# Re-timing of the hand-made schedule: key and gate products interleaved with the input groups, and the recurrent-gate groups, transposes, mixing and scan chain moved

A Trainium2 kernel in Tile, reviewed for correctness before it was run.

## The reference

~~~python
import numpy as np
import jax
import jax.numpy as jnp
def _softmax(x, axis=-1):
    return jax.nn.softmax(x, axis=axis)
def _gelu(x):
    return jax.nn.gelu(x, approximate=True)
def _silu(x):
    return jax.nn.silu(x)
def _sigmoid(x):
    return jax.nn.sigmoid(x)
def _layernorm(x, axis=-1, eps=1e-05):
    m = jnp.mean(x, axis=axis, keepdims=True)
    v = jnp.var(x, axis=axis, keepdims=True)
    return (x - m) / jnp.sqrt(v + eps)
def _scatter_add(tgt, idx, src, axis=0):
    return tgt.at[idx].add(src)
def _segment_sum(src, seg, n):
    return jax.ops.segment_sum(src, seg, n)
kernel_name = 'mk_prb_d1_jaxref_r4_004917'
def setup_inputs(seed: int=0):
    np.random.seed(seed)
    _w = jnp.asarray
    def _L0_attn_setup():
        import jax, jax.numpy as jnp
        from jax import lax
        import numpy as np
        DIM = 256
        HID = 384
        K = 4
        C_CONST = 8.0
        def _hawk_forward(x, Wg, Wi, conv_w, conv_b, lru_Wi, lru_bi, lru_Wg, lru_bg, lam, Wo):
            H = Wg.shape[0]
            k = conv_w.shape[-1]
            gate = jnp.einsum('bsd,hd->bsh', x, Wg)
            u = jnp.einsum('bsd,hd->bsh', x, Wi)
            y = lax.conv_general_dilated(u.transpose(0, 2, 1), conv_w, window_strides=(1,), padding=[(k - 1, 0)], dimension_numbers=('NCH', 'OIH', 'NCH'), feature_group_count=H) + conv_b[None, :, None]
            y = y.transpose(0, 2, 1)
            ig = jax.nn.sigmoid(jnp.einsum('bsh,gh->bsg', y, lru_Wi) + lru_bi)
            rg = jax.nn.sigmoid(jnp.einsum('bsh,gh->bsg', y, lru_Wg) + lru_bg)
            alpha = jnp.exp(-C_CONST * jax.nn.softplus(lam) * rg)
            beta = jnp.sqrt(1.0 - alpha ** 2 + 1e-06)
            xbeta = beta * ig * y
            def combine(c1, c2):
                a1, b1 = c1
                a2, b2 = c2
                return (a1 * a2, a2 * b1 + b2)
            _, h = lax.associative_scan(combine, (alpha, xbeta), axis=1)
            return jnp.einsum('bsh,dh->bsd', jax.nn.gelu(gate, approximate=False) * h, Wo)
        key = jax.random.key(seed)
        ks = jax.random.split(key, 12)
        d, h = (DIM, HID)
        x = jax.random.normal(ks[0], (4, 1024, d), dtype=jnp.float32)
        Wg = jax.random.normal(ks[1], (h, d), dtype=jnp.float32) * d ** (-0.5)
        Wi = jax.random.normal(ks[2], (h, d), dtype=jnp.float32) * d ** (-0.5)
        conv_w = jax.random.normal(ks[3], (h, 1, K), dtype=jnp.float32) * (1.0 / K) ** 0.5
        conv_b = jax.random.normal(ks[4], (h,), dtype=jnp.float32) * 0.02
        lru_Wi = jax.random.normal(ks[5], (h, h), dtype=jnp.float32) * h ** (-0.5)
        lru_bi = jnp.zeros((h,), dtype=jnp.float32)
        lru_Wg = jax.random.normal(ks[6], (h, h), dtype=jnp.float32) * h ** (-0.5)
        lru_bg = jnp.zeros((h,), dtype=jnp.float32)
        lam = jnp.linspace(-4.323, -9.0, h, dtype=jnp.float32)
        Wo = jax.random.normal(ks[7], (d, h), dtype=jnp.float32) * h ** (-0.5)
        return {'x': x, 'Wg': Wg, 'Wi': Wi, 'conv_w': conv_w, 'conv_b': conv_b, 'lru_Wi': lru_Wi, 'lru_bi': lru_bi, 'lru_Wg': lru_Wg, 'lru_bg': lru_bg, 'lam': lam, 'Wo': Wo}
    _L0_attn_in = _L0_attn_setup()
    def _L0_ffn_setup():
        import jax, jax.numpy as jnp
        import numpy as np
        DIM = 256
        def _reference_tuple_inner(x, W_r, W_k, W_v, mu_r, mu_k):
            B, T, C = x.shape
            x_prev = jnp.concatenate([jnp.zeros((B, 1, C), x.dtype), x[:, :-1, :]], axis=1)
            xr = mu_r * x + (1.0 - mu_r) * x_prev
            xk = mu_k * x + (1.0 - mu_k) * x_prev
            r = jax.nn.sigmoid(jnp.einsum('btc,dc->btd', xr, W_r))
            k = jnp.einsum('btc,dc->btd', xk, W_k)
            k_act = jnp.square(jax.nn.relu(k))
            out = r * jnp.einsum('btc,dc->btd', k_act, W_v)
            new_state = x[:, -1, :]
            return (out, new_state)
        key = jax.random.key(seed)
        ks = jax.random.split(key, 6)
        B, T, C = (8, 512, DIM)
        x = jax.random.normal(ks[0], (B, T, C), dtype=jnp.float32)
        s = 1.0 / np.sqrt(C)
        W_r = jax.random.uniform(ks[1], (C, C), jnp.float32, -s, s)
        W_k = jax.random.uniform(ks[2], (C, C), jnp.float32, -s, s)
        W_v = jax.random.uniform(ks[3], (C, C), jnp.float32, -s, s)
        mu_r = jax.random.uniform(ks[4], (C,), jnp.float32)
        mu_k = jax.random.uniform(ks[5], (C,), jnp.float32)
        return {'x': x, 'W_r': W_r, 'W_k': W_k, 'W_v': W_v, 'mu_r': mu_r, 'mu_k': mu_k}
    _L0_ffn_in = _L0_ffn_setup()
    _d = {'L0_attn_x': _L0_attn_in['x'], 'L0_attn_Wg': _L0_attn_in['Wg'], 'L0_attn_Wi': _L0_attn_in['Wi'], 'L0_attn_conv_w': _L0_attn_in['conv_w'], 'L0_attn_conv_b': _L0_attn_in['conv_b'], 'L0_attn_lru_Wi': _L0_attn_in['lru_Wi'], 'L0_attn_lru_bi': _L0_attn_in['lru_bi'], 'L0_attn_lru_Wg': _L0_attn_in['lru_Wg'], 'L0_attn_lru_bg': _L0_attn_in['lru_bg'], 'L0_attn_lam': _L0_attn_in['lam'], 'L0_attn_Wo': _L0_attn_in['Wo'], 'L0_ffn_W_r': _L0_ffn_in['W_r'], 'L0_ffn_W_k': _L0_ffn_in['W_k'], 'L0_ffn_W_v': _L0_ffn_in['W_v'], 'L0_ffn_mu_r': _L0_ffn_in['mu_r'], 'L0_ffn_mu_k': _L0_ffn_in['mu_k']}
    _x0 = _d['L0_attn_x']
    _d['L0_attn_x'] = jax.random.normal(jax.random.fold_in(jax.random.key(seed), 1), (8, 1024, 256), dtype=_x0.dtype)
    del _x0
    return _d
def reference(L0_attn_x, L0_attn_Wg, L0_attn_Wi, L0_attn_conv_w, L0_attn_conv_b, L0_attn_lru_Wi, L0_attn_lru_bi, L0_attn_lru_Wg, L0_attn_lru_bg, L0_attn_lam, L0_attn_Wo, L0_ffn_W_r, L0_ffn_W_k, L0_ffn_W_v, L0_ffn_mu_r, L0_ffn_mu_k):
    def _L0_attn_ref(x, Wg, Wi, conv_w, conv_b, lru_Wi, lru_bi, lru_Wg, lru_bg, lam, Wo):
        import jax, jax.numpy as jnp
        from jax import lax
        import numpy as np
        DIM = 256
        HID = 384
        K = 4
        C_CONST = 8.0
        def _hawk_forward(x, Wg, Wi, conv_w, conv_b, lru_Wi, lru_bi, lru_Wg, lru_bg, lam, Wo):
            H = Wg.shape[0]
            k = conv_w.shape[-1]
            gate = jnp.einsum('bsd,hd->bsh', x, Wg)
            u = jnp.einsum('bsd,hd->bsh', x, Wi)
            y = lax.conv_general_dilated(u.transpose(0, 2, 1), conv_w, window_strides=(1,), padding=[(k - 1, 0)], dimension_numbers=('NCH', 'OIH', 'NCH'), feature_group_count=H) + conv_b[None, :, None]
            y = y.transpose(0, 2, 1)
            ig = jax.nn.sigmoid(jnp.einsum('bsh,gh->bsg', y, lru_Wi) + lru_bi)
            rg = jax.nn.sigmoid(jnp.einsum('bsh,gh->bsg', y, lru_Wg) + lru_bg)
            alpha = jnp.exp(-C_CONST * jax.nn.softplus(lam) * rg)
            beta = jnp.sqrt(1.0 - alpha ** 2 + 1e-06)
            xbeta = beta * ig * y
            def combine(c1, c2):
                a1, b1 = c1
                a2, b2 = c2
                return (a1 * a2, a2 * b1 + b2)
            _, h = lax.associative_scan(combine, (alpha, xbeta), axis=1)
            return jnp.einsum('bsh,dh->bsd', jax.nn.gelu(gate, approximate=False) * h, Wo)
        return _hawk_forward(x, Wg, Wi, conv_w, conv_b, lru_Wi, lru_bi, lru_Wg, lru_bg, lam, Wo)
    def _L0_ffn_ref(x, W_r, W_k, W_v, mu_r, mu_k):
        import jax, jax.numpy as jnp
        import numpy as np
        DIM = 256
        def _reference_tuple_inner(x, W_r, W_k, W_v, mu_r, mu_k):
            B, T, C = x.shape
            x_prev = jnp.concatenate([jnp.zeros((B, 1, C), x.dtype), x[:, :-1, :]], axis=1)
            xr = mu_r * x + (1.0 - mu_r) * x_prev
            xk = mu_k * x + (1.0 - mu_k) * x_prev
            r = jax.nn.sigmoid(jnp.einsum('btc,dc->btd', xr, W_r))
            k = jnp.einsum('btc,dc->btd', xk, W_k)
            k_act = jnp.square(jax.nn.relu(k))
            out = r * jnp.einsum('btc,dc->btd', k_act, W_v)
            new_state = x[:, -1, :]
            return (out, new_state)
        return _reference_tuple_inner(x, W_r, W_k, W_v, mu_r, mu_k)[0]
    x = L0_attn_x
    xn = _layernorm(x, axis=-1)
    x = x + _L0_attn_ref(xn, L0_attn_Wg, L0_attn_Wi, L0_attn_conv_w, L0_attn_conv_b, L0_attn_lru_Wi, L0_attn_lru_bi, L0_attn_lru_Wg, L0_attn_lru_bg, L0_attn_lam, L0_attn_Wo) + _L0_ffn_ref(xn, L0_ffn_W_r, L0_ffn_W_k, L0_ffn_W_v, L0_ffn_mu_r, L0_ffn_mu_k)
    return x
_drawn_inputs = setup_inputs
def setup_inputs(seed=0):
    import zlib
    import numpy as np
    out = dict(_drawn_inputs(seed))
    spreads = {'L0_attn_lru_bi': (0.0, 0.662), 'L0_attn_lru_bg': (0.0, 0.8)}
    factors = {'L0_ffn_W_r': 3.364, 'L0_ffn_mu_r': 6.77}
    for name, (base, spread) in spreads.items():
        noise = np.random.default_rng([zlib.crc32(name.encode()), seed]).standard_normal(out[name].shape)
        drawn = base * np.exp(spread * noise) if base else spread * noise
        out[name] = jnp.asarray(drawn.astype(out[name].dtype))
    for name, factor in factors.items():
        out[name] = (out[name] * factor).astype(out[name].dtype)
    return out
~~~

## The kernel before

This version passed the check below.

~~~python
from contextlib import ExitStack
import concourse.bass as bass
import concourse.tile as tile
from concourse import mybir
from concourse._compat import with_exitstack
from concourse.masks import make_identity
F32 = mybir.dt.float32
AF = mybir.ActivationFunctionType
ALU = mybir.AluOpType
P = 128
NT = 512
K = 4
LN_EPS = 1e-5
BETA_EPS = 1e-6
HC = 3
DC = 2
COL_CONV_W = 0
COL_CONV_B = COL_CONV_W + K * HC
COL_BI = COL_CONV_B + HC
COL_BG = COL_BI + HC
COL_LAM = COL_BG + HC
COL_MU_R = COL_LAM + HC
COL_MU_K = COL_MU_R + DC
COLS = COL_MU_K + DC
@with_exitstack
def kernel_body(
    ctx: ExitStack,
    tc: tile.TileContext,
    x: bass.AP,
    params: bass.AP,
    w_g: bass.AP,
    w_i: bass.AP,
    lru_wi: bass.AP,
    lru_wg: bass.AP,
    w_o: bass.AP,
    w_r: bass.AP,
    w_k: bass.AP,
    w_v: bass.AP,
    out: bass.AP,
):
    nc = tc.nc
    B, S, D = x.shape
    TT = S // P
    HALVES = [slice(h * NT, (h + 1) * NT) for h in range(2)]
    assert S == 2 * NT
    const = ctx.enter_context(tc.tile_pool(name="const", bufs=1))
    psum = ctx.enter_context(tc.tile_pool(name="psum", bufs=1, space=bass.MemoryType.PSUM))
    def fixed(name, shape, dtype=F32):
        return const.tile([P] + shape, dtype, tag=name, name=name)
    weights, sums = {}, {}
    par = fixed("par", [COLS])
    half_b = fixed("half_b", [2 * HC])
    mu_rest = fixed("mu_rest", [2 * DC])
    ident = fixed("ident", [P])
    ln_eps = fixed("ln_eps", [1])
    beta_eps = fixed("beta_eps", [1])
    xs = [fixed(f"x{n}", [TT, D]) for n in range(2)]
    ress = [fixed(f"res{n}", [TT, D]) for n in range(2)]
    mvs = [fixed(f"mv{n}", [TT, nc.vector.BN_AGGR_DIM]) for n in range(3)]
    st = fixed("st", [TT, nc.vector.BN_STATS_DIM])
    stds = [fixed(f"std{n}", [TT]) for n in range(2)]
    xnT = fixed("xnT", [DC, S + 1])
    mixes = {"k": fixed("xk", [DC, S]), "r": fixed("xr", [DC, S])}
    u = fixed("u", [HC, S + K - 1])
    y = fixed("y", [HC, S])
    gs = [fixed(f"g{n}", [HC, S]) for n in range(2)]
    tr, ti, q = fixed("tr", [HC, S]), fixed("ti", [HC, S]), fixed("q", [HC, S])
    xsum = fixed("xsum", [4, NT])
    ysum = fixed("ysum", [4, NT])
    tf = xsum.rearrange("p a b -> p (a b)").rearrange("p (t d) -> p t d", d=D)
    def key_home(s):
        home = ysum.rearrange("p a b -> p (a b)") if s < B - 1 else xs[0].rearrange("p t d -> p (t d)")
        return home.rearrange("p (c s) -> p c s", s=S)
    fives = [fixed(f"five{n}", [NT]) for n in range(3)]
    banks = [psum.tile([P, NT], F32, tag=f"bank{n}", name=f"bank{n}") for n in range(8)]
    warm = fives[0].bitcast(mybir.dt.bfloat16)[:, 0:NT]
    free = list(range(8))
    five_next = [0]
    def take():
        return free.pop(0)
    def give(b):
        free.append(b)
    def column(c):
        return par[:, c : c + 1]
    def load_weight(engine, name, src):
        weights[name] = fixed(f"w_{name}", list(src.shape)[1:])
        engine.dma_start(weights[name], src)
    def decay_rate():
        lam = par[:, COL_LAM : COL_LAM + HC]
        e, z, z2, s, sp, rate = (fixed(f"sp_{n}", [HC]) for n in ("e", "z", "z2", "s", "sp", "rate"))
        nc.scalar.activation(e, lam, AF.Abs)
        nc.scalar.activation(e, e, AF.Exp, scale=-1.0)
        nc.vector.tensor_scalar(z, e, 2.0, None, ALU.add)
        nc.vector.reciprocal(z, z)
        nc.vector.tensor_tensor(z, z, e, ALU.mult)
        nc.vector.tensor_tensor(z2, z, z, ALU.mult)
        nc.vector.tensor_scalar(s, z2, 1.0 / 19.0, None, ALU.mult)
        for n in range(17, 1, -2):
            nc.vector.scalar_tensor_tensor(s, s, 1.0 / n, z2, ALU.add, ALU.mult)
        nc.vector.scalar_tensor_tensor(s, s, 1.0, z, ALU.add, ALU.mult)
        nc.vector.tensor_scalar(sp, lam, 0.0, None, ALU.max)
        nc.vector.scalar_tensor_tensor(sp, s, 2.0, sp, ALU.mult, ALU.add)
        nc.vector.tensor_scalar(rate, sp, -4.0, None, ALU.mult)
        return rate
    U_GROUPS = [(("i", 0), ("i", 1)), (("i", 2), ("g", 0)), (("g", 1), ("g", 2))]
    L_GROUPS = [(("lg", 0), ("lg", 1)), (("lg", 2), ("li", 0)), (("li", 1), ("li", 2))]
    def block(row, c):
        w, m = row
        return weights[w][:, c, m * P : (m + 1) * P]
    def weight_sums(engine, group):
        top, low = group
        s = fixed(f"s_{top[0]}{top[1]}", [4, P])
        engine.tensor_tensor(s[:, 0, :], block(low, 0), block(low, 1), ALU.add)
        engine.tensor_tensor(s[:, 2, :], block(top, 0), block(low, 0), ALU.subtract)
        engine.tensor_tensor(s[:, 1, :], s[:, 0, :], block(top, 0), ALU.subtract)
        engine.tensor_tensor(s[:, 3, :], block(top, 1), s[:, 1, :], ALU.subtract)
        sums[group] = s
    def token_sums(dst, b11, b12, b21, b22, pair=None):
        nc.gpsimd.tensor_tensor(dst[:, 0, :], b12, b11, ALU.subtract)
        nc.gpsimd.tensor_tensor(dst[:, 2, :], b22, dst[:, 0, :], ALU.subtract)
        nc.gpsimd.tensor_tensor(dst[:, 1, :], b22, b12, ALU.subtract)
        nc.gpsimd.tensor_tensor(dst[:, 3, :], b21, dst[:, 2, :], ALU.subtract)
    def product(b, lhsT, rhs, start=False):
        nc.tensor.matmul(banks[b], lhsT, rhs, start=start, stop=True, skip_group_check=True)
    steps = []
    clock = [0.0]
    end_of = {}
    def at(t, f, *args):
        steps.append((t, len(steps), f, args))
    def pe(name, length, f, *args):
        at(clock[0], f, *args)
        clock[0] += length
        end_of[name] = clock[0]
    def now():
        return clock[0]
    class Group:
        def __init__(self, name, group, chunk, tsum, out, third=None):
            self.name, self.group, self.chunk, self.tsum = name, group, chunk, tsum
            self.out, self.third = out, third
            self.bank = {}
        def step(self, n):
            top, low = self.group
            S, T, chunk, third = sums.get(self.group), self.tsum, self.chunk, self.third
            bank = self.bank
            extra = 1 if third else 0
            def s1():
                bank["A"], bank["C"] = take(), take()
                product(bank["A"], block(top, 0), chunk(0, 0), start=True)
                product(bank["C"], sums[self.group][:, 0, :], T[:, 0, :], start=True)
            def seed():
                bank["B"] = take()
                nc.scalar.copy(banks[bank["B"]], banks[bank["A"]])
            def five():
                self.five = fives[five_next[0] % 3]
                five_next[0] += 1
                nc.scalar.copy(self.five, banks[bank["C"]])
            def s2():
                product(bank["A"], block(top, 1), chunk(1, 0))
                if third:
                    product(bank["A"], block(top, 2), third(0))
                product(bank["B"], sums[self.group][:, 1, :], T[:, 2, :])
            def fork_c():
                nc.vector.tensor_tensor(banks[bank["C"]], banks[bank["B"]], self.five, ALU.add)
            def s3():
                product(bank["B"], sums[self.group][:, 2, :], T[:, 1, :])
                product(bank["C"], sums[self.group][:, 3, :], chunk(1, 1))
                if third:
                    product(bank["C"], block(top, 2), third(1))
            def fork_d():
                if third:
                    bank["D"] = take()
                    d = banks[bank["D"]]
                else:
                    d = self.out(1, 1, None)
                nc.vector.tensor_tensor(d, banks[bank["B"]], self.five, ALU.add)
            def s4():
                product(bank["B"], block(low, 1), T[:, 3, :])
                if third:
                    product(bank["B"], block(low, 2), third(0))
            def s5():
                product(bank["D"], block(low, 2), third(1))
            def evict(key, r, h):
                self.out(r, h, banks[bank[key]])
                give(bank[key])
            t = now()
            if n == 1:
                pe(f"{self.name}.1", 2, s1)
                at(t + 1.1, seed)
                at(t + 2.1, five)
            elif n == 2:
                pe(f"{self.name}.2", 2 + extra, s2)
                at(t + 1.1 + extra, evict, "A", 0, 0)
                at(now() + 0.1, fork_c)
                self.after_c = now() + 0.1
            elif n == 3:
                assert t > self.after_c
                pe(f"{self.name}.3", 2 + extra, s3)
                at(t + 1.1, fork_d)
                self.after_d = t + 1.1
                at(now() + 0.1, evict, "C", 0, 1)
                if not third:
                    at(t + 2.0, self.out, 1, 1, "sbuf")
            elif n == 4:
                assert t > self.after_d
                pe(f"{self.name}.4", 1 + extra, s4)
                at(now() + 0.1, evict, "B", 1, 0)
            else:
                assert t > self.after_d
                pe(f"{self.name}.5", 1, s5)
                at(now() + 0.1, evict, "D", 1, 1)
    def u_out(s):
        g = gs[s % 2]
        def place(gi, r, h, src):
            w, m = U_GROUPS[gi][r]
            if w == "i":
                dst = u[:, m, K - 1 + h * NT : K - 1 + (h + 1) * NT]
                if src is None:
                    return dst
                if not isinstance(src, str):
                    nc.scalar.copy(dst, src)
            else:
                dst = g[:, m, HALVES[h]]
                if src is None:
                    return dst
                nc.scalar.activation(dst, dst if isinstance(src, str) else src, AF.Gelu)
        return place
    def l_out(gi, r, h, src):
        w, m = L_GROUPS[gi][r]
        dst, b = (tr, HC) if w == "lg" else (ti, 0)
        nc.scalar.activation(
            dst[:, m, HALVES[h]], src, AF.Tanh, bias=half_b[:, b + m : b + m + 1], scale=0.5
        )
    def u_group(s, gi):
        place = u_out(s)
        return Group(
            f"u{gi}_{s}",
            U_GROUPS[gi],
            lambda c, h: xnT[:, c, 1 + h * NT : 1 + (h + 1) * NT],
            xsum,
            lambda r, h, src: place(gi, r, h, src),
        )
    def l_group(s, gi):
        return Group(
            f"l{gi}_{s}",
            L_GROUPS[gi],
            lambda c, h: y[:, c, HALVES[h]],
            ysum,
            lambda r, h, src: l_out(gi, r, h, src),
            third=lambda h: y[:, 2, HALVES[h]],
        )
    def load(s, t, n):
        nc.sync.dma_start(
            xs[s % 2][:, t : t + n, :],
            x[s, t * P : (t + n) * P, :].rearrange("(t p) d -> p t d", p=P),
        )
    def load_again(s):
        nc.sync.dma_start(ress[s % 2], x[s].rearrange("(t p) d -> p t d", p=P))
    def stats(s, t, n):
        for a in range(t, t + n):
            nc.vector.bn_stats(st[:, a, :], xs[s % 2][:, a, :])
        for a in range(t, t + n):
            nc.vector.bn_aggr(mvs[s % 3][:, a, :], st[:, a, :])
    def deviation(s, t=0, n=TT):
        nc.scalar.activation(
            stds[s % 2][:, t : t + n], mvs[s % 3][:, t : t + n, 1], AF.Sqrt, bias=ln_eps
        )
    def inverse(s, t, n):
        r, m = stds[s % 2][:, t : t + n], mvs[s % 3][:, t : t + n, 0]
        nc.vector.reciprocal(r, r)
        nc.vector.scalar_tensor_tensor(m, m, -1.0, r, ALU.mult, ALU.mult)
    def normalize(s, t, n, engine=None):
        for a in range(t, t + n):
            xa = xs[s % 2][:, a, :]
            r, m = stds[s % 2][:, a : a + 1], mvs[s % 3][:, a, 0:1]
            if engine is nc.vector:
                nc.vector.tensor_scalar(xa, xa, r, m, ALU.mult, ALU.add)
            else:
                nc.scalar.activation(xa, xa, AF.Identity, bias=m, scale=r)
    def transposes(s, c, h):
        b = take()
        for t in range(4):
            nc.tensor.matmul(
                banks[b][:, t * P : (t + 1) * P],
                xs[s % 2][:, 4 * h + t, c * P : (c + 1) * P],
                ident,
                is_transpose=True,
                start=(t == 0),
                stop=True,
                skip_group_check=True,
            )
        tbank[s, c, h] = b
    tbank = {}
    def put_transposed(s, c, h):
        b = tbank.pop((s, c, h))
        nc.scalar.copy(xnT[:, c, 1 + h * NT : 1 + (h + 1) * NT], banks[b])
        give(b)
    def x_sums():
        def half(c, h):
            return xnT[:, c, 1 + h * NT : 1 + (h + 1) * NT]
        token_sums(xsum, half(0, 0), half(0, 1), half(1, 0), half(1, 1))
    def y_sums():
        def half(c, h):
            return y[:, c, HALVES[h]]
        token_sums(ysum, half(0, 0), half(0, 1), half(1, 0), half(1, 1))
    MU = {"k": COL_MU_K, "r": COL_MU_R}
    def mix_before(which, c):
        n = MU[which] - COL_MU_R + c
        nc.scalar.activation(
            mixes[which][:, c, :], xnT[:, c, 0:S], AF.Copy, scale=mu_rest[:, n : n + 1]
        )
    def mix(which, c):
        dst = mixes[which][:, c, :]
        nc.vector.scalar_tensor_tensor(
            dst, xnT[:, c, 1 : S + 1], column(MU[which] + c), dst, ALU.mult, ALU.add
        )
    def key(m, h):
        b = take()
        for c in range(DC):
            product(b, block(("k", m), c), mixes["k"][:, c, HALVES[h]], start=(c == 0))
        kbank[m, h] = b
    kbank = {}
    def key_relu(s, m, h):
        ka = key_home(s)
        b = kbank.pop((m, h))
        nc.scalar.activation(ka[:, m, HALVES[h]], banks[b], AF.Relu)
        give(b)
    def key_square(s, h):
        ka = key_home(s)
        nc.scalar.activation(ka[:, :, HALVES[h]], ka[:, :, HALVES[h]], AF.Square)
    def by_token(w, lhs, t, chunks):
        b = take()
        for j in range(2):
            for c in range(chunks):
                nc.tensor.matmul(
                    banks[b][:, j * D : (j + 1) * D],
                    lhs[:, c, (t + j) * P : (t + j + 1) * P],
                    weights[w][:, c, :],
                    start=(j == 0 and c == 0),
                    stop=True,
                    skip_group_check=True,
                )
        return b
    token_bank = {}
    def two_tiles(b):
        return banks[b].rearrange("p (j d) -> p j d", j=2)
    def r_product(t):
        token_bank["r", t] = by_token("r", mixes["r"], t, DC)
    def r_tanh(t):
        b = token_bank.pop(("r", t))
        nc.scalar.activation(tf[:, t : t + 2, :], two_tiles(b), AF.Tanh, scale=0.5)
        give(b)
    def v_product(s, t):
        token_bank["v", t] = by_token("v", key_home(s), t, DC)
    def value(t):
        b = token_bank.pop(("v", t))
        o = tf[:, t : t + 2, :]
        nc.vector.scalar_tensor_tensor(o, o, 1.0, two_tiles(b), ALU.add, ALU.mult)
        give(b)
    def add_value(s, h):
        o = ress[s % 2][:, 4 * h : 4 * h + 4, :]
        nc.vector.scalar_tensor_tensor(o, tf[:, 4 * h : 4 * h + 4, :], 0.5, o, ALU.mult, ALU.add)
    def o_product(s, t):
        token_bank["o", t] = by_token("o", gs[s % 2], t, HC)
    def add_hawk(s, t, pieces=1):
        b = token_bank.pop(("o", t))
        n = 2 // pieces
        for j in range(0, 2, n):
            o = ress[s % 2][:, t + j : t + j + n, :]
            nc.vector.tensor_tensor(o, o, two_tiles(b)[:, j : j + n, :], ALU.add)
            rows = out_rows(s, t + j, n)
            nc.sync.dma_start(rows, o)
        give(b)
    def out_rows(s, t, n):
        return out[s, t * P : (t + n) * P, :].rearrange("(t p) d -> p t d", p=P)
    def conv_first(m):
        nc.scalar.activation(
            y[:, m, :],
            u[:, m, 0:S],
            AF.Identity,
            bias=column(COL_CONV_B + m),
            scale=column(COL_CONV_W + m),
        )
    def conv_rest(m, k):
        nc.vector.scalar_tensor_tensor(
            y[:, m, :],
            u[:, m, k : k + S],
            column(COL_CONV_W + k * HC + m),
            y[:, m, :],
            ALU.mult,
            ALU.add,
        )
    def decay(m):
        r = rate[:, m : m + 1]
        nc.scalar.activation(tr[:, m, :], tr[:, m, :], AF.Exp, bias=r, scale=r)
    def decay_square(m):
        nc.scalar.activation(q[:, m, :], tr[:, m, :], AF.Square)
    def decay_rest(m):
        nc.vector.tensor_scalar(q[:, m, :], q[:, m, :], -1.0, 1.0, ALU.mult, ALU.add)
    def beta(m):
        nc.scalar.activation(q[:, m, :], q[:, m, :], AF.Sqrt, bias=beta_eps)
    def gated_input(m, p=slice(0, S)):
        nc.vector.scalar_tensor_tensor(ti[:, m, p], ti[:, m, p], 1.0, y[:, m, p], ALU.add, ALU.mult)
    def scaled_input(m, p=slice(0, S)):
        nc.vector.scalar_tensor_tensor(ti[:, m, p], ti[:, m, p], 0.5, q[:, m, p], ALU.mult, ALU.mult)
    def recur(m, p=slice(0, S)):
        before = 0.0 if p.start == 0 else q[:, m, p.start - 1 : p.start]
        nc.vector.tensor_tensor_scan(q[:, m, p], tr[:, m, p], ti[:, m, p], before, ALU.mult, ALU.add)
    def gated_state(s, m, p=slice(0, S)):
        g = gs[s % 2]
        nc.vector.tensor_tensor(g[:, m, p], g[:, m, p], q[:, m, p], ALU.mult)
    def tp(s):
        for h in range(2):
            for c in range(DC):
                pe(f"t{c}{h}_{s}", 0.5, transposes, s, c, h)
                at(now() + 0.1, put_transposed, s, c, h)
    def keys(s, h, m):
        pe(f"k{m}{h}_{s}", 2, key, m, h)
        at(now() + 0.1, key_relu, s, m, h)
        if m == 1:
            at(now() + 0.7, key_square, s, h)
    def gates(s, t):
        pe(f"r{t}_{s}", 2, r_product, t)
        at(now() + 0.1, r_tanh, t)
    def values(s, t):
        pe(f"v{t}_{s}", 2, v_product, s, t)
        at(now() + 0.1, value, t)
        if t % 4 == 2:
            at(now() + 0.6, add_value, s, t // 4)
    def outs(s, t, pieces=1):
        pe(f"o{t}_{s}", 3, o_product, s, t)
        at(now() + 0.1, add_hawk, s, t, pieces)
    def mixing(act, dve):
        for n, (which, c) in enumerate((w, c) for w in "kr" for c in range(DC)):
            at(act + 1.3 * n, mix_before, which, c)
            at(dve + 1.6 * n, mix, which, c)
    def chain(s, b):
        if s + 2 < B:
            at(b + 7.2, deviation, s + 2)
            at(b + 26, inverse, s + 2, 0, TT)
        for m in range(HC):
            at(b + [7.3, 8.5, 10.5][m], beta, m)
            at(b + [0.5, 1.7, 7.5][m], gated_input, m)
            at(b + [9, 14.5, 20][m], scaled_input, m)
            for h in range(2):
                at(b + [10.5, 16, 21.5][m] + 1.5 * h, recur, m, HALVES[h])
            at(b + [13.3, 18.8, 24.3][m], gated_state, s, m)
    def convolution(act, dve):
        for m in range(HC):
            at(act + 3 * m, conv_first, m)
            for k in range(1, K):
                at(dve + 4.5 * m + 1.5 * (k - 1), conv_rest, m, k)
    def decays(b):
        for m in range(HC):
            at(b + [0.3, 0.4, 3.4][m], decay, m)
            at(b + [4, 5.2, 6.2][m], decay_square, m)
            at(b + [5.5, 6.5, 9][m], decay_rest, m)
    with tc.manual_schedule():
        nc.vector.memset(warm, 0.0)
        nc.gpsimd.memset(ln_eps, LN_EPS)
        nc.gpsimd.memset(beta_eps, BETA_EPS)
        make_identity(nc, ident)
        for t in range(0, TT, 2):
            load(0, t, 2)
            if t == 2:
                load_weight(nc.scalar, "i", w_i)
                nc.scalar.dma_start(par, params)
                nc.scalar.preload_act_table(AF.Sqrt)
        load_weight(nc.sync, "g", w_g)
        load_weight(nc.sync, "k", w_k)
        load_weight(nc.sync, "r", w_r)
        load_weight(nc.sync, "lg", lru_wg)
        load_weight(nc.sync, "li", lru_wi)
        load(1, 0, TT)
        load_weight(nc.sync, "v", w_v)
        load_weight(nc.sync, "o", w_o)
        nc.gpsimd.memset(xnT[:, :, 0:1], 0.0)
        nc.gpsimd.memset(u[:, :, 0 : K - 1], 0.0)
        for n in range(16):
            nc.tensor.matmul(banks[n % 8], warm[:, 0:P], warm, start=True, stop=True)
        for t in range(0, TT, 2):
            stats(0, t, 2)
            deviation(0, t, 2)
            inverse(0, t, 2)
            normalize(0, t, 1, nc.vector)
            normalize(0, t + 1, 1)
        for g in U_GROUPS:
            weight_sums(nc.gpsimd, g)
        clock[0] = -3.0
        tp(0)
        at(-0.5, x_sums)
        nc.vector.tensor_scalar(half_b, par[:, COL_BI : COL_BG + HC], 0.5, None, ALU.mult)
        nc.vector.tensor_scalar(
            mu_rest, par[:, COL_MU_R : COL_MU_K + DC], -1.0, 1.0, ALU.mult, ALU.add
        )
        mixing(1.0, 4.5)
        clock[0] = 0.0
        rate = None
        lgs = {}
        for s in range(B):
            b = now()
            first, last = s == 0, s == B - 1
            us = [u_group(s, n) for n in range(3)]
            ls = [l_group(s, n) for n in range(3)]
            before = lgs.get(s - 1)
            us[0].step(1)
            if before:
                before.step(4)
            us[0].step(2)
            if before:
                before.step(5)
                chain(s - 1, b)
            us[1].step(1)
            us[0].step(3)
            us[1].step(2)
            us[0].step(4)
            us[2].step(1)
            us[1].step(3)
            us[2].step(2)
            us[1].step(4)
            keys(s, 0, 0)
            us[2].step(3)
            keys(s, 0, 1)
            us[2].step(4)
            keys(s, 1, 0)
            keys(s, 1, 1)
            at(b + 30, load_again, s)
            convolution(b + (12 if first else 20), b + (15.2 if first else 27.5))
            if first:
                at(b + 24, stats, 1, 0, TT)
                at(b + 30, deviation, 1)
                at(b + 31, inverse, 1, 0, TT)
            if not last:
                for t in range(TT):
                    at(b + (35 if first else 41) + t, normalize, s + 1, t, 1)
                for t in range(0, TT, 2):
                    gates(s, t)
                for t in range(0, TT, 2):
                    values(s, t)
                at(now() - 0.1, y_sums)
                if not first:
                    for t in range(0, TT - 2, 2):
                        outs(s - 1, t)
                tp(s + 1)
                if s + 2 < B:
                    if first:
                        at(b + 10, load, s + 2, 0, TT)
                    if s + 3 < B:
                        at(now() + 1, load, s + 3, 0, TT)
                    at(now() + 18, stats, s + 2, 0, 4)
                    at(now() + 22, stats, s + 2, 4, 4)
                at(now() + 2, x_sums)
                mixing(now() + 2, now() + 9)
                ls[0].step(1)
                if not first:
                    outs(s - 1, TT - 2)
                ls[0].step(2)
                ls[1].step(1)
                ls[0].step(3)
                ls[1].step(2)
                ls[0].step(4)
                ls[2].step(1)
                ls[0].step(5)
                decays(now())
                ls[1].step(3)
                ls[2].step(2)
                ls[1].step(4)
                ls[1].step(5)
                ls[2].step(3)
                lgs[s] = ls[2]
            else:
                gates(s, 0)
                for t in range(0, TT, 2):
                    values_at = None
                    outs(s - 1, t)
                at(now() - 6, y_sums)
                ls[0].step(1)
                gates(s, 2)
                ls[0].step(2)
                ls[1].step(1)
                ls[0].step(3)
                ls[1].step(2)
                ls[0].step(4)
                ls[2].step(1)
                ls[0].step(5)
                ls[1].step(3)
                decays(now())
                ls[2].step(2)
                ls[1].step(4)
                ls[1].step(5)
                ls[2].step(3)
                gates(s, 4)
                ls[2].step(4)
                ls[2].step(5)
                e = now()
                at(e - 7, gated_input, 0)
                for m in range(HC):
                    at(e + [0.3, 1, 2][m], beta, m)
                    if m:
                        at(e + 0.3 + m / 10, gated_input, m, slice(0, NT))
                for h in range(2):
                    for m in range(HC):
                        if m and h:
                            at(e + 5 + m, gated_input, m, slice(NT, S))
                        at(e + 1 + 4 * h + m, scaled_input, m, HALVES[h])
                        at(e + 1.1 + 4 * h + m, recur, m, HALVES[h])
                        at(e + 1.2 + 4 * h + m, gated_state, s, m, HALVES[h])
                gates(s, 6)
                for t in range(0, TT, 2):
                    values(s, t)
                for t in range(0, TT, 2):
                    outs(s, t, 2)
        def constants():
            nonlocal rate
            rate = decay_rate()
        at(31.0, constants)
        for n, g in enumerate(L_GROUPS):
            at(20.0 + n, weight_sums, nc.gpsimd, g)
        for _, _, f, args in sorted(steps, key=lambda e: e[:2]):
            f(*args)
_OUTS = [((8, 1024, 256), "float32")]
def kernel(**inputs):
    import numpy as _np
    import concourse.bacc as _bacc
    import concourse.tile as _tile
    from concourse import mybir as _mybir
    from concourse.bass_utils import run_bass_kernel_spmd as _run
    given = {k: _np.asarray(v) for k, v in inputs.items()}
    def transposed(w):
        w = w.T
        return _np.ascontiguousarray(w.reshape(-1, P, w.shape[1]).transpose(1, 0, 2))
    def columns(v):
        return v.reshape(-1, P).T
    attn = {k[len("L0_attn_") :]: v for k, v in given.items() if k.startswith("L0_attn_")}
    ffn = {k[len("L0_ffn_") :]: v for k, v in given.items() if k.startswith("L0_ffn_")}
    params = _np.concatenate(
        [columns(attn["conv_w"][:, 0, k]) for k in range(K)]
        + [columns(attn[n]) for n in ("conv_b", "lru_bi", "lru_bg", "lam")]
        + [columns(ffn[n]) for n in ("mu_r", "mu_k")],
        axis=1,
    )
    laid = {
        "x": attn["x"],
        "params": params,
        "w_g": transposed(attn["Wg"]),
        "w_i": transposed(attn["Wi"]),
        "lru_wi": transposed(attn["lru_Wi"]),
        "lru_wg": transposed(attn["lru_Wg"]),
        "w_o": transposed(attn["Wo"]),
        "w_r": transposed(ffn["W_r"]),
        "w_k": transposed(ffn["W_k"]),
        "w_v": transposed(ffn["W_v"]),
    }
    nc = _bacc.Bacc("TRN2", target_bir_lowering=False, num_devices=1)
    arrays, args = {}, []
    for name, a in laid.items():
        a = _np.ascontiguousarray(a)
        arrays[f"in_{name}_dram"] = a
        args.append(nc.dram_tensor(f"in_{name}_dram", a.shape, _mybir.dt.from_np(a.dtype), kind="ExternalInput").ap())
    for i, (shape, dtype) in enumerate(_OUTS):
        dt = _mybir.dt.from_np(_np.dtype(dtype))
        args.append(nc.dram_tensor(f"out_{i}_dram", shape, dt, kind="ExternalOutput").ap())
    with _tile.TileContext(nc) as tc:
        kernel_body(tc, *args)
    r = _run(nc, [arrays], core_ids=[0])
    got = tuple(r.results[0][f"out_{i}_dram"] for i in range(len(_OUTS)))
    return got[0]
~~~

## The change

The change fills TensorE's waiting time between the steps of the fast-multiplication groups. Key products, and the first two gate products, move in between the steps of the `U_GROUPS`. The transposes of the next batch move in between the steps of the `L_GROUPS`. The VectorE scan chain is packed closer, with `gated_state` moved behind all scans, and the VectorE part of the mixing and the statistics of batch `s + 2` start sooner after the transposes. The arithmetic stays the same; only the times handed to `at` and the order of the `pe` calls differ.

~~~diff
--- before.py
+++ after.py
@@ -439,12 +439,12 @@
             at(b + 26, inverse, s + 2, 0, TT)
         for m in range(HC):
             at(b + [7.3, 8.5, 10.5][m], beta, m)
             at(b + [0.5, 1.7, 7.5][m], gated_input, m)
-            at(b + [9, 14.5, 20][m], scaled_input, m)
+            at(b + [9, 13, 17.5][m], scaled_input, m)
             for h in range(2):
-                at(b + [10.5, 16, 21.5][m] + 1.5 * h, recur, m, HALVES[h])
-            at(b + [13.3, 18.8, 24.3][m], gated_state, s, m)
+                at(b + [10.3, 14.4, 19][m] + 1.5 * h, recur, m, HALVES[h])
+            at(b + [23, 24.5, 26][m], gated_state, s, m)
     def convolution(act, dve):
         for m in range(HC):
             at(act + 3 * m, conv_first, m)
             for k in range(1, K):
@@ -509,73 +509,75 @@
             if before:
                 before.step(5)
                 chain(s - 1, b)
             us[1].step(1)
+            keys(s, 0, 0)
             us[0].step(3)
             us[1].step(2)
+            keys(s, 0, 1)
             us[0].step(4)
             us[2].step(1)
             us[1].step(3)
+            keys(s, 1, 0)
             us[2].step(2)
             us[1].step(4)
-            keys(s, 0, 0)
+            keys(s, 1, 1)
             us[2].step(3)
-            keys(s, 0, 1)
+            gates(s, 0)
+            gates(s, 2)
             us[2].step(4)
-            keys(s, 1, 0)
-            keys(s, 1, 1)
             at(b + 30, load_again, s)
-            convolution(b + (12 if first else 20), b + (15.2 if first else 27.5))
+            convolution(b + (12 if first else 22), b + (15.2 if first else 28))
             if first:
                 at(b + 24, stats, 1, 0, TT)
                 at(b + 30, deviation, 1)
                 at(b + 31, inverse, 1, 0, TT)
             if not last:
                 for t in range(TT):
                     at(b + (35 if first else 41) + t, normalize, s + 1, t, 1)
-                for t in range(0, TT, 2):
-                    gates(s, t)
+                gates(s, 4)
+                gates(s, 6)
                 for t in range(0, TT, 2):
                     values(s, t)
                 at(now() - 0.1, y_sums)
                 if not first:
-                    for t in range(0, TT - 2, 2):
-                        outs(s - 1, t)
+                    outs(s - 1, 0)
+                    outs(s - 1, 2)
+                ls[0].step(1)
+                if not first:
+                    outs(s - 1, 4)
+                ls[0].step(2)
+                ls[1].step(1)
                 tp(s + 1)
                 if s + 2 < B:
                     if first:
                         at(b + 10, load, s + 2, 0, TT)
                     if s + 3 < B:
                         at(now() + 1, load, s + 3, 0, TT)
-                    at(now() + 18, stats, s + 2, 0, 4)
-                    at(now() + 22, stats, s + 2, 4, 4)
-                at(now() + 2, x_sums)
-                mixing(now() + 2, now() + 9)
-                ls[0].step(1)
+                    at(now() + 14, stats, s + 2, 0, 4)
+                    at(now() + 18, stats, s + 2, 4, 4)
+                at(now() + 1.5, x_sums)
+                mixing(now() + 2, now() + 5)
+                ls[0].step(3)
                 if not first:
-                    outs(s - 1, TT - 2)
-                ls[0].step(2)
-                ls[1].step(1)
-                ls[0].step(3)
+                    outs(s - 1, 6)
+                ls[0].step(4)
                 ls[1].step(2)
-                ls[0].step(4)
-                ls[2].step(1)
                 ls[0].step(5)
                 decays(now())
+                ls[2].step(1)
                 ls[1].step(3)
                 ls[2].step(2)
                 ls[1].step(4)
                 ls[1].step(5)
                 ls[2].step(3)
                 lgs[s] = ls[2]
             else:
-                gates(s, 0)
                 for t in range(0, TT, 2):
-                    values_at = None
                     outs(s - 1, t)
                 at(now() - 6, y_sums)
                 ls[0].step(1)
-                gates(s, 2)
+                gates(s, 4)
                 ls[0].step(2)
                 ls[1].step(1)
                 ls[0].step(3)
                 ls[1].step(2)
@@ -587,9 +589,9 @@
                 ls[2].step(2)
                 ls[1].step(4)
                 ls[1].step(5)
                 ls[2].step(3)
-                gates(s, 4)
+                gates(s, 6)
                 ls[2].step(4)
                 ls[2].step(5)
                 e = now()
                 at(e - 7, gated_input, 0)
@@ -603,9 +605,8 @@
                             at(e + 5 + m, gated_input, m, slice(NT, S))
                         at(e + 1 + 4 * h + m, scaled_input, m, HALVES[h])
                         at(e + 1.1 + 4 * h + m, recur, m, HALVES[h])
                         at(e + 1.2 + 4 * h + m, gated_state, s, m, HALVES[h])
-                gates(s, 6)
                 for t in range(0, TT, 2):
                     values(s, t)
                 for t in range(0, TT, 2):
                     outs(s, t, 2)
~~~

## The check

The check is the build for the chip, then a run in the instruction-level simulator with its race detector on. The run must end, and the outputs must be finite and agree with the reference within bounds. The ways it can end:

A. it passes
B. a data race: two accesses to the same memory (SBUF, PSUM or DRAM) that nothing orders, a PSUM bank conflict among them
C. a semaphore race: a wait that different increments can meet, or an increment or clear that is not ordered with a wait and can change what the wait sees
D. deadlock or hang: instructions wait on each other for ever, whether the build finds the cycle, the simulator stops, or the run times out
E. NaN or inf turns up in an output or on the way
F. wrong values: finite, but they differ from the reference by more than the check allows
G. a read of memory that was never written or still holds another tile's data, or an access out of bounds
H. the build refuses the kernel: no space, an operand or instruction that the hardware rules do not allow, or a check of the builder such as low-precision accumulation
I. the chip stops the program with an error

## The review, before the run

All steps are sorted by time and then emitted, and Tile orders accesses by emission order. Semaphores are therefore not the risk. The risk is a reader whose time is now below its writer's, because Tile will keep that wrong order faithfully.

**Trip 0, PE clock after the change.**
- us0.1 0–2, us0.2 2–4, us1.1 4–6, key(0,0) 6–8, us0.3 8–10, us1.2 10–12
- key 12–14, us0.4 14–15, us2.1 15–17, us1.3 17–19

**Convolution in trip 0 (least trusted).** `convolution(b + (12 if first else 22), ...)` keeps 12 for the first trip, so `conv_first` runs at 12, 15 and 18.
- `conv_first(1)` reads `u[:, 1, 0:S]`. The first half of that row comes from bank B of us0, by `at(now() + 0.1, evict, "B", 1, 0)`, at 15.1. The old schedule had it at 11.1. The read at 15.0 is emitted first.
- `conv_first(2)` at 18 reads `u[:, 2, 0:S]`. Its second half is evicted from bank C of us1 at 19.1, against 15.1 before.
- Only the three pad columns of `u` were memset, so columns 3–514 of row 1 and 515 onwards of row 2 were never written in trip 0. The simulator holds NaN there.
- `conv_rest` accumulates onto `y`, so the NaN stays. Through `y_sums`, the lru products, the scan and `o_product` it reaches the output of batch 0.

Later trips are safe here. `conv_first` is at b+22, 25 and 28, and the last writes to those rows are at b+13.1, 18.1 and 22.1.

**Decays, trips 0–6.** `decays(now())` now precedes `ls[2].step(1)`, which takes 2, and then `ls[1].step(3)`, which takes 3.
- `decay(2)` is at d+3.4, while the eviction that writes `tr[:, 2, HALVES[1]]` is at d+5.1. It was d+3.1 before.
- The exponential works on old contents, unwritten in trip 0, and the tanh then overwrites its result. The square and scan use tanh in place of the decay. This alone would give wrong values.

**Mixing in trip 0.** `mixing(1.0, 4.5)` puts `mix("k", 1)` at 6.1, while `key(0, 0)` now reads that chunk at 6.0. The product lacks the `mu_k * x` part of channels 128–255. That is finite but wrong.

**Checked and sound.**
- `tf` shares memory with `xsum`. `gates(s, 0)` and `gates(s, 2)` overwrite rows 0 and 1, last read in us2 steps 1 and 3. Row 3 is read by step 4, before `gates(s, 6)`.
- `key_home` shares `ysum`. The previous `before.step(4)` reads row 3 before the first key ReLU writes.
- In the last batch the keys go to `xs[0]`, free after the transposes of batch 6.
- PSUM banks: at most seven of eight are held in a middle trip, around `tp(s + 1)` and at `outs(s - 1, 6)`. `take()` does not run dry.
- Written bits: the Trainium skill page on PSUM says engine writes leave the bits alone, so seeds need them already set. The warm-up and every later use write a whole bank, so they are.
- The asserts on `after_c` and `after_d` hold, for example us0.3 at 8 against 4.1 and ls0.3 at 66 against 62.1.
- The scan chain: `scaled_input` follows `beta` and `gated_input`, `recur` ends at b+20.5, and `gated_state` starts at b+23.
- Steady mixing: the last `mix` is at 9.8 after the transposes, well ahead of the next trip's keys.
- x loads and statistics: `load(s + 3)` follows `tp(s + 1)`, and `deviation` follows `stats`.
- No shapes, dtypes or operand rules change, so the build has nothing new to refuse.

The first bad event in the run should be `conv_first(1)` of batch 0 taking NaN from unwritten `u`. It may be reported as NaN or as an unwritten read. NaN is likelier, since unwritten memory is filled with it and it also reaches the output.

A 2%, B 1%, C 1%, D 2%, E 55%, F 9%, G 28%, H 1%, I 1%.

Forecast: E.

## The result

The version read memory that it had not written, or went out of bounds.

~~~text
RuntimeError: Attempt to read data for sbuf tensor u_80 (id: 25) accessed memory that's partially uninitialized
~~~

## The repair

A later version passed the same check. Against the failing version:

~~~diff
--- before.py
+++ after.py
@@ -451,9 +451,9 @@
                 at(dve + 4.5 * m + 1.5 * (k - 1), conv_rest, m, k)
     def decays(b):
         for m in range(HC):
-            at(b + [0.3, 0.4, 3.4][m], decay, m)
-            at(b + [4, 5.2, 6.2][m], decay_square, m)
-            at(b + [5.5, 6.5, 9][m], decay_rest, m)
+            at(b + [0.3, 0.4, 5.3][m], decay, m)
+            at(b + [3, 4, 6.5][m], decay_square, m)
+            at(b + [5, 6, 9][m], decay_rest, m)
     with tc.manual_schedule():
         nc.vector.memset(warm, 0.0)
         nc.gpsimd.memset(ln_eps, LN_EPS)
@@ -526,7 +526,7 @@
             gates(s, 2)
             us[2].step(4)
             at(b + 30, load_again, s)
-            convolution(b + (12 if first else 22), b + (15.2 if first else 28))
+            convolution(b + (15 if first else 22), b + (18 if first else 28))
             if first:
                 at(b + 24, stats, 1, 0, TT)
                 at(b + 30, deviation, 1)
~~~

## Which parts matter

Each of these was run through the same check:

- only the part of the repair at lines 454 to 456 (from `at(b + [0.3, 0.4, 3.4][m], decay, m)`) of the failing version: read memory that it had not written, or went out of bounds, as before
- only the part of the repair at lines 529 to 529 (from `convolution(b + (12 if first else 22), b + (15.2 if first else 28))`) of the failing version: read memory that it had not written, or went out of bounds ("RuntimeError: Attempt to read data for sbuf tensor tr_84 (id: 29) accessed memory that's partially uninitialized")

## Why

**What orders the accesses.** The steps are emitted in the order `sorted(steps, key=lambda e: e[:2])` gives. A read whose time is below its writer's time is emitted before the write, and nothing puts it right afterwards.

**The fault in `u`.** The key products were inserted among the `U_GROUPS` steps, so the evictions that fill `u` came later. The first trip's `convolution(b + (12 if first else 22), ...)` kept its 12. TensorE's clock in trip 0 runs:

- us0.1 0–2, us0.2 2–4, us1.1 4–6, key 6–8, us0.3 8–10
- us1.2 10–12, key 12–14, us0.4 14–15, us2.1 15–17, us1.3 17–19

`conv_first(1)` is at 12 + 3 = 15.0. The first half of `u` row 1 is the eviction of bank "B" after us0.4, at 15.1 (11.1 before the change). The row's second half was written at 9.1 by `fork_d`, and the pad columns by the memset. Columns 3–514 are still unwritten, which fits "partially uninitialized" for `u_80`.

`conv_first(2)` at 18 is early too: the second half of row 2 is evicted at 19.1. Both are ScalarE instructions, and `conv_first(1)` is emitted first. The message names neither the row nor the instruction, so that choice rests on the arithmetic.

**The second fault, in `tr`.** `decays(now())` now stands before `ls[2].step(1)` (length 2) and `ls[1].step(3)` (length 3). With d as its start, the eviction that writes the second half of `tr` row 2 is at d + 5.1 (d + 3.1 before). `decay(2)` still reads it at d + 3.4.

**The repair, by the runs.**

- The `decays` part alone fails as before, so `u` is a fault of its own.
- The `convolution` part alone removes the `u` error and then stops on `tr_84`, so `tr` is a second, independent fault. Both parts are needed.
- With 15, `conv_first` runs at 15, 18 and 21, after 10.1, 15.1 and 19.1.
- With 5.3, `decay(2)` follows 5.1.

Both are cures: the read now follows the write that holds the right value, and the repaired version passed with its values compared.

**Repair values the order does not need.** The following were not run on their own.

- The new `dve` start of 18: with 15.2, `conv_rest` at 15.2, 19.7 and 24.2 would still follow `conv_first` at 15, 18 and 21.
- The new `decay_square` and `decay_rest` times: the old 4, 5.2, 6.2 and 5.5, 6.5, 9 already follow `decay` at 0.3, 0.4, 5.3.

By this arithmetic the changes 12 to 15 and 3.4 to 5.3 cure both faults on their own; with the other times kept, any convolution start above 13.1 and below 15.2, and any third decay time above 5.1 and below 6.2, would order these reads (not run).

**Not settled.** By the same counting, trip 0's first key product is at 6.0 and `mix("k", 1)` at 4.5 + 1.6 = 6.1. The repair touches neither, and that version passed. By that order the repaired kernel still forms this product from an incomplete chunk, which shifts some of batch 0's feed-forward values, by less than the check allows; a chip would run the same order, so the passing check does not clear it. No run isolates it.

## On a chip

It would do harm: `conv_first` would compute from whatever bytes SBUF happened to hold, spoiling batch 0. In batches 0 to 6 the second half of `tr` row 2 would enter the scan as the raw tanh instead of the decay. This rests on the emission order in the code; no run on a chip is shown.

## The review in hindsight

The review named the cause but chose another letter. It found `conv_first(1)` at 15.0 against the eviction at 15.1, and also the `decay(2)` fault that the run with only the `convolution` part then hit.

The step that went wrong is "NaN is likelier, since unwritten memory is filled with it and it also reaches the output." That weighed where the NaN would end up, while the question is what fails first. NaN can appear only after the read has gone through. `conv_first(1)` is itself a read of never-written bytes, so a simulator that tracks unwritten memory objects at that instruction, before any arithmetic. Counting events from the read onward would have favoured G over E.

The mixing finding, "That is finite but wrong.", was left without a size. The repaired version keeps those times and passed, so it was not enough to fail the check, though by the printed times the wrong order is still there.

## What to carry to other kernels

In a schedule written as absolute times, inserting work on one engine moves the times taken from the running clock after that point, but not the literal offsets counted from an earlier point. After such a change, list each literal offset with the latest write to what it reads, and recompute both, the first trip separately, because it has its own offsets and its buffers are still unwritten. When one early read is found, go on: here two independent ones each stopped the run, fixing either alone still failed, and a third, by the same counting, stayed within what the check allows. If the early read is by a ScalarE or VectorE instruction, as here, and touches unwritten SBUF, expect the simulator to stop at the read and not at a later NaN.
